# A change to a kernel

A Trainium2 kernel in raw Bass. Each change is traced through the code before it is run; then its result is given, and at the end why.

## The inputs

The reference program's inputs, by name, type and shape:

~~~text
x: float32 [2, 256, 64, 64]
L0_conv_w_qkv: float32 [768, 256]
L0_conv_w_proj: float32 [256, 256]
L1_conv_g_w: float32 [256, 256]
L1_conv_g_b: float32 [256]
L1_conv_theta_w: float32 [64, 64]
L1_conv_theta_b: float32 [64]
L1_conv_phi_w: float32 [64, 192]
L1_conv_phi_b: float32 [64]
L1_conv_W_w: float32 [256, 256]
L1_conv_W_b: float32 [256]
L1_conv_bn_gamma: float32 [256]
L1_conv_bn_beta: float32 [256]
L1_conv_bn_mean: float32 [256]
L1_conv_bn_var: float32 [256]
~~~

## The kernel

This version passes the check below. Parts that the changes do not touch are left out, as marked.

~~~python
from collections import namedtuple
from contextlib import ExitStack
import concourse.bass as bass
from concourse import mybir
ALU = mybir.AluOpType
ACT = mybir.ActivationFunctionType
AX = mybir.AxisListType
F32 = mybir.dt.float32
F16 = mybir.dt.float16
BF16 = mybir.dt.bfloat16
I32 = mybir.dt.int32
B, C, H, W = 2, 256, 64, 64
N = H * W
CT = C // 128
HEADS, D = 8, 32
G = 4
NG = HEADS // G
CH = 512
NC = N // CH
JT = N // 128
CM = C // 4
M = N // 4
MT = M // 128
# ... lines 24 to 29 left out
PS = 1024.0
WS = 256.0
YS = 1.0 / (QS * WS)
# ... lines 33 to 39 stand in the diff
UNITS = NC * JT * G
GROUPS = -(-UNITS // GROUP)
def group_size(k):
    return min(GROUP, UNITS - k * GROUP)
def exps_through(c, j):
    return ((c * JT + j) * G + G - 1) // GROUP + 1
def adds_through(j):
    return max(1, sum(1 for t in SUM_V if t <= j) - 1)
# ... lines 48 to 55 left out
SIDES = [("g", c, k) for c in range(NC) for k in range(CT)] + [("gt", m, 0) for m in range(MT)]
# ... lines 57 to 64 left out
KB = 1024
def conv_seq(nc, x, wqkv, wproj, gw, tw, pw, ww, vectors, biases, out, r_dram, r1_dram):
    x_v = x.rearrange("b (t p) n -> b p t n", p=128)
    out_v = out.rearrange("b (t p) n -> b p t n", p=128)
    with ExitStack() as root:
# ... lines 70 to 73 left out
        def sb(ctx, name, shape, dt=F32):
            return ctx.enter_context(nc.sbuf_tensor(unique(name), shape, dt))
        def sem(ctx, name):
            return ctx.enter_context(nc.semaphore(unique(name)))
        scores6 = root.enter_context(nc.psum_tensor("scores6", [128, 6 * CH], F32))
        bank = [scores6[:, i * 3 * CH:(i + 1) * 3 * CH] for i in range(2)]
        psOL = root.enter_context(nc.psum_tensor("psOL", [128, 2 * CH], F32))
        psO, psL = psOL[:, 0:CH], psOL[:, CH:2 * CH]
# ... lines 82 to 88 stand in the diff
        sA = sb(root, "sA", [128, CT, 4])
        ident = sb(root, "ident", [128, 128])
# ... lines 91 to 128 stand in the diff
        s_w = sem(root, "s_w")
        s_zero = sem(root, "s_zero")
        s_sp = sem(root, "s_sp")
        s_id = sem(root, "s_id")
        s_hd = sem(root, "s_hd")
        s_cw = sem(root, "s_cw")
        s_sq0 = sem(root, "s_sq0")
        s_bn = sem(root, "s_bn")
# ... lines 137 to 144 stand in the diff
                 (pw_sb[:, 1, :], pw[128 - CM:, :])]
        LOADED = 16 * (len(loads) + len(small))
        SPREAD = 2 + 16 * 2 * G
        once = [s_wq, s_wqs, s_w, s_zero, s_sp, s_id, s_hd, s_cw, s_sq0, s_bn, s_clean, s_past] + s_x
        def load_x(sp, b, c):
            cs = slice(c * CH, (c + 1) * CH)
# ... lines 151 to 154 left out
                def _(pool):
                    for s in sems[0::5]:
                        pool.sem_clear(s)
                @block.vector
                def _(dve):
                    for s in sems[1::5]:
                        dve.sem_clear(s)
                @block.scalar
                def _(act):
                    for s in sems[2::5]:
                        act.sem_clear(s)
                @block.tensor
                def _(pe):
                    for s in sems[3::5]:
                        pe.sem_clear(s)
                @block.sync
                def _(sp):
                    for s in sems[4::5]:
                        sp.sem_clear(s)
# ... lines 174 to 236 left out
        def projection(g):
            s_mm = sem(root, f"s_mm_{g}")
            s_ev = sem(root, f"s_ev_{g}")
            s_hi = sem(root, f"s_hi_{g}")
            s_xh = sem(root, f"s_xh_{g}")
            s_xl = sem(root, f"s_xl_{g}")
            s_sq = sem(root, f"s_sqr_{g}")
# ... lines 244 to 252 stand in the diff
                def unit(c, k):
                    w = 3 * c + k
                    if w >= 6:
                        pe.wait_ge(s_ev, c - 1)
# ... lines 257 to 286 left out
            def scalar(act, loaded, room, q_free):
# ... lines 288 to 295 left out
                for c in range(NC):
                    if c + 1 < NC:
                        high(c + 1)
                    act.wait_ge(s_mm, 2 * c + 2)
# ... lines 300 to 306 stand in the diff
                        act.wait_ge(s_nx, max(1, c - 2))
                    act.wait_ge(s_hi, c + 1)
                    nc.scalar.activation(sq[c % 2], staged[c % 2][:, :, 0, :], ACT.Square).then_inc(s_sq, 1)
                    act.wait_ge(s_vm, c + 1)
                    nc.scalar.activation(V[:, 4 * c:4 * c + 4, :].rearrange("p j n -> p (j n)"), slot(3 * c + 2),
                                         ACT.Copy, scale=1.0 / (QS * WS)).then_inc(s_ve, 1)
            def vector(dve, between):
# ... lines 314 to 326 left out
                for c in range(NC):
# ... lines 328 to 330 left out
                    nc.vector.scalar_tensor_tensor(out=staged[c % 2][:, :, 1, :], in0=both_units(c), scalar=1.0 / WS,
                                                   in1=staged[c % 2][:, :, 0, :], op0=ALU.mult, op1=ALU.subtract
                                                   ).then_inc(s_ev, 1)
                    if c >= 2:
                        largest(c - 1)
# ... lines 336 to 361 stand in the diff
            s_pv = sem(root, f"s_pv_{g}")
            s_add = sem(root, f"s_add_{g}")
            s_sum = sem(root, f"s_sum_{g}")
            s_o_free = sem(root, f"s_o_free_{g}")
            s_l_free = sem(root, f"s_l_free_{g}")
            s_out = sem(root, f"s_out_{g}")
            s_inv = sem(root, f"s_inv_{g}")
            s_r = sem(root, f"s_ri_{g}")
# ... lines 370 to 391 stand in the diff
                    for i in range(group_size(k)):
# ... lines 393 to 401 stand in the diff
                            last = nc.tensor.matmul(bank[k % 2][m * D:(m + 1) * D, i * CH:(i + 1) * CH],
                                                    KS[0:3 * D, h, j * 128 + m * D:j * 128 + (m + 1) * D],
                                                    QS2[c % 2][0:3 * D, h, :], start=True, stop=True)
                    last.then_inc(s_ready, 1)
# ... lines 406 to 427 left out
                for k in range(GROUPS):
# ... lines 429 to 431 left out
                    if k == 0:
                        pe.wait_ge(s_nx, NC)
                        nc.tensor.matmul(guard, heads[:], top, start=True, stop=True).then_inc(s_tr, 1)
                    if k == 2:
                        pe.wait_ge(s_b, 2)
# ... lines 437 to 446 stand in the diff
                        if odd or at + 1 == end:
                            values(n, odd * CH // 2, (odd + 1) * CH // 2)
                            at += 1
                        else:
# ... lines 451 to 458 stand in the diff
                if j in SUM_D:
                    for k in range(2):
                        act.wait_ge(s_dma[k], 16 * (c * len(SUM_D) + SUM_D.index(j) + 1))
                else:
                    act.wait_ge(s_add, c * ADDS + adds_through(j))
            def room(act):
                for m in range(NC * JT - RING // G, NC * JT - RING // G + 2):
                    slot_free(act, m)
            def scalar(act):
# ... lines 468 to 478 stand in the diff
                    nc.scalar.activation(P[:, u % RING:u % RING + size, :],
                                         bank[k % 2][:, 0:size * CH].rearrange("p (u n) -> p u n", n=CH),
# ... lines 481 to 487 stand in the diff
                    dve.wait_ge(s_out, 16 * c)
                elif ahead:
                    dve.wait_ge(ahead.signals["out"], 16 * NC)
                nc.vector.tensor_copy(L[:], both(c)).then_inc(s_l_free, 1)
            def vector(dve, at, room):
                dve.wait_ge(s_tr, 1)
                nc.vector.tensor_reduce(bound[:, 0:1], guard, AX.X, ALU.max).then_inc(s_b, 1)
                dve.wait_ge(s_b, 1)
                nc.vector.tensor_tensor(bound[:, 2:3], bound[:, 0:1], bound[:, 0:1], ALU.mult).then_inc(s_b, 1)
                dve.wait_ge(s_tr, 2)
                nc.vector.tensor_reduce(worst[:, at:at + 1], guard[0:1, 0:128], AX.X, ALU.max).then_inc(s_b, 1)
                if room:
# ... lines 500 to 506 stand in the diff
                        r = (c * JT + j) * G % RING
                        new = acc[c % 2]
                        if n == 0:
                            r0 = (c * JT + SUM_V[0]) * G % RING
# ... lines 511 to 514 left out
                        if j == JT - 1:
                            nc.vector.tensor_tensor(new[:, 0:2, :], old[:, 0:2, :], P[:, r:r + 2, :], ALU.add)
                            output_out(dve, c)
                            nc.vector.tensor_tensor(new[:, 2:G, :], old[:, 2:G, :], P[:, r + 2:r + G, :], ALU.add
# ... lines 519 to 525 stand in the diff
                sums_out(dve, NC - 1)
            def gpsimd(pool, clean):
                for c in range(NC):
                    if c == 2 and clean:
                        pool.wait_ge(s_out, 16)
                        clean(pool)
                    for i, j in enumerate(SUM_D):
# ... lines 533 to 545 stand in the diff
                                nc.gpsimd.dma_start(dst, src, accum_op=ALU.add).then_inc(s_dma[k], 16)
# ... lines 547 to 584 stand in the diff
            Gp = view(SECOND_AT + 16 * KB, (1, CT, M))[:, 0]
            keys = view(SECOND_AT + 24 * KB, (1, 2, CH // 4))[0:CM, 0]
            pooled = view(SECOND_AT + 25 * KB, (1, 2, CH // 4))[:, 0]
            ww_sb = view(SECOND_AT + 26 * KB, (1, CT, C))[:, 0]
# ... lines 589 to 591 left out
            l1 = view(SECOND_AT + 29 * KB + 128, (1, 1, JT))[:, 0, 0]
            stat = view(SECOND_AT + 29 * KB + 256, (1, 2, JT))[:, 0]
            m16 = view(SECOND_AT + 29 * KB + 512, (1, 1, JT), F16)[:, 0, 0]
            TA = view(LATE, (1, 1, N), F16)[:, 0, 0]
            TB = view(LATE + 8 * KB, (1, 1, N), F16)[:, 0, 0]
            PA = view(LATE + 16 * KB, (1, 1, M), F16)[:, 0, 0]
            PB = view(LATE + 18 * KB, (1, 1, M), F16)[:, 0, 0]
            GTh = view(LATE + 20 * KB, (1, MT, C), F16)[:, 0]
            GTl = view(LATE + 24 * KB, (1, MT, C), F16)[:, 0]
            z = view(LATE + 28 * KB, (1, 2, CH))[:, 0]
            res = view(LATE + 32 * KB, (1, 2, CH))[:, 0]
            Rb = [junk[:, k, :].rearrange("p (g n) -> p g n", n=CH) for k in range(2)] + [z, res]
            s_ww = sem(root, "s_ww")
            s_back = sem(root, "s_back")
            s_rec = sem(root, "s_rec")
            s_rc = [sem(root, f"s_rc{k}") for k in range(3)]
# ... lines 608 to 613 stand in the diff
            s_yl = sem(root, "s_yl")
            s_pad = sem(root, "s_pad1")
            s_tp = sem(root, "s_tp")
            s_th = sem(root, "s_th")
            s_hi = sem(root, "s_hi1")
            s_lo = sem(root, "s_lo1")
            s_pool = sem(root, "s_pool")
            s_ph = sem(root, "s_ph")
# ... lines 622 to 633 left out
            s_tr = sem(root, "s_tr")
# ... lines 635 to 641 left out
            s_y = sem(root, "s_y")
            s_yf = sem(root, "s_yf")
            s_res = sem(root, "s_res")
            s_st = sem(root, "s_st1")
            ROWS = [0, 1, NC - 1, NC]
# ... lines 647 to 649 left out
            HALF = JT // 2
# ... lines 651 to 679 left out
            def tensor(pe, b, between):
                def broadcast(c):
# ... lines 682 to 686 left out
                    for g in range(NG):
                        rows = slice(32 * g, 32 * g + G)
                        last = nc.tensor.matmul(spread_to(c)[:, g * CH:(g + 1) * CH], spread[rows, :],
                                                Rr[rows, c * CH:(c + 1) * CH], start=True, stop=True)
                    last.then_inc(s_bc, 1)
                def project(c, t):
                    u = CT * c + t
                    pe.wait_ge(s_norm, c + 1)
                    if u >= 4:
# ... lines 696 to 702 stand in the diff
                    if c >= 2:
                        pe.wait_ge(s_th, c - 1)
                        pe.wait_ge(s_pool, c - 1)
# ... lines 706 to 710 left out
                def side(s):
# ... lines 712 to 723 left out
                    elif kind == "gt":
                        pe.wait_ge(s_gp, CT * x + CT)
                        for t in range(CT):
                            last = nc.tensor.matmul(side_bank(s)[:, 0:C], Gp[:, t, x * 128:(x + 1) * 128],
                                                    ww_sb[:, t, :], start=(t == 0), stop=(t == CT - 1))
                    else:
                        pe.wait_ge(s_mb, HALF)
                        last = nc.tensor.transpose(side_bank(s)[0:HALF, 0:128], stat[:, 0, 0:HALF], ident[:, :])
                    last.then_inc(s_side, 1)
# ... lines 733 to 738 stand in the diff
                if between:
                    keep_busy(slot(0), 6)
# ... lines 741 to 897 left out
            def results(dve, c):
                ns = bass.ds(c * CH, CH)
                for t in range(CT):
                    dve.wait_ge(s_y, c * 2 + t + 5)
                    nc.vector.scalar_tensor_tensor(
                        out=z[:, t, :], in0=psOL[:, t * CH:(t + 1) * CH], scalar=sA[:, t, 3:4],
                        in1=R1[:, ns], op0=ALU.mult, op1=ALU.mult).then_inc(s_yf, 1)
                    dve.wait_ge(s_yf, c * 2 + t + 3)
                    dve.wait_ge(s_st, c * 32 + 16 * (t + 1))
                    nc.vector.scalar_tensor_tensor(
                        out=res[:, t, :], in0=z[:, t, :], scalar=sA[:, t, 2:3],
# ... lines 909 to 915 stand in the diff
                    else:
# ... lines 917 to 923 stand in the diff
                    dve.wait_ge(s_mm, u + 1)
                    nc.vector.tensor_tensor(X[:, t, cs], X[:, t, cs], slot(u % 4), ALU.add).then_inc(s_ev, 1)
                def low(u):
                    c, t = divmod(u, CT)
                    cs = slice(c * CH, (c + 1) * CH)
# ... lines 929 to 1053 left out
            def sync(sp, b, dram, following):
                def rows(k):
                    cs = slice(ROWS[k] * CH, ROWS[k + 1] * CH)
                    for g in range(NG):
                        sp.dma_start(Rr[32 * g:32 * g + G, cs], r_dram[dram, g * G:(g + 1) * G, cs]).then_inc(s_rc[k], 16)
                if b is not None:
# ... lines 1060 to 1065 stand in the diff
                sp.wait_ge(s_back, 16 * NG)
                rows(2)
                for n in range(len(BUFFERS), len(BY_DMA)):
                    sp.wait_ge(s_norm, BY_DMA[n - len(BUFFERS)] + 1)
# ... lines 1070 to 1081 left out
                for c in range(NC):
                    for t in range(CT):
                        sp.wait_ge(s_res, c * 2 + t + 1)
                        sp.dma_start(out_v[dram, :, t, c * CH:(c + 1) * CH], res[:, t, :]).then_inc(s_st, 16)
# ... lines 1086 to 1100 stand in the diff
        for g in range(NG):
            attend.append(attention(g, project[g], attend[-1] if attend else None))
        layer1 = second_layer(attend[-1], [a.signals["out"] for a in attend])
        first_sems = [s for p in project + attend for s in p.sems]
# ... lines 1105 to 1113 left out
        with nc.Block() as block:
            @block.tensor
            def _(pe):
                pe.wait_ge(s_hd, 2)
                pe.wait_ge(s_wqs, 2)
                for b in range(B):
                    if b:
                        pe.wait_ge(s_clean, CLEAN * b - 1)
                        pe.sem_inc(s_past, 1)
                    project[0].tensor(pe, None)
                    attend[0].tensor(pe, (layer1.signals["yf"], CT * NC + 2) if b else None)
                    project[1].tensor(pe, attend[0].tensor_end)
                    attend[1].tensor(pe, (attend[0].signals["l_free"], NC))
                    if b:
                        pe.wait_ge(s_clean, CLEAN * b)
                        pe.sem_inc(s_past, 1)
                    layer1.tensor(pe, b, attend[1].tensor_end)
# ... lines 1131 to 1171 left out
            def _(pool):
                gpsimd_setup(pool)
                for b in range(B):
                    attend[0].gpsimd(pool, clean_second if b else None)
                    attend[1].gpsimd(pool, None)
                    layer1.gpsimd(pool, b, clean_first if b + 1 < B else None)
            @block.sync
            def _(sp):
                sync_setup(sp)
                for b in range(B):
                    if b:
                        sp.wait_ge(s_clean, CLEAN * b - 1)
                        sp.sem_inc(s_past, 1)
                    project[0].sync(sp)
                    attend[0].sync(sp, b)
                    if b:
# ... lines 1188 to 1196 stand in the diff
                    with nc.Block() as block:
                        @block.tensor
                        def _(pe):
                            project[g].tensor(pe, None)
                        @block.scalar
                        def _(act):
                            project[g].scalar(act, 16 if g == 0 else None, None, None)
                        @block.vector
                        def _(dve):
                            project[g].vector(dve, None)
                        @block.sync
                        def _(sp):
                            if g == 0:
                                for c in range(NC):
# ... lines 1211 to 1217 stand in the diff
                        Kst = view(RING_AT + 8 * KB, (1, 1, N), F16)[:, 0, 0]
                        Pg = view(RING_AT + 16 * KB, (1, 2, CH))[:, 0]
                        rec = view(RING_AT + 20 * KB, (1, 1, CH))[:, 0, 0]
# ... lines 1221 to 1232 left out
                        for h in range(G):
                            rows = slice(h * D, (h + 1) * D)
                            with nc.Block() as block:
                                @block.gpsimd
                                def _(pool):
                                    pool.sem_inc(s_m, 1)
                                @block.vector
                                def _(dve):
                                    nc.vector.memset(Qst[96:128, :], 0.0)
                                    nc.vector.memset(Kst[96:128, :], 0.0).then_inc(s_set, 1)
                                    dve.wait_ge(s_set, 1)
                                    nc.vector.memset(Kst[96:97, :], MW)
                                    nc.vector.memset(L[:], 1.0)
                                    nc.vector.memset(Ls[:, g, NC - 1, :], 1.0)
                                    nc.vector.memset(one, 1.0).then_inc(s_set, 1)
                                    with dve.Fori(0, JT) as it:
                                        for k in range(2):
                                            dve.wait_ge(s_s, it * 2 + k + 1)
                                            nc.vector.tensor_reduce(mp[:, bass.ds(it, 1), k], scores6[:, 0:4 * CH],
                                                                    AX.X, ALU.max).then_inc(s_m, 1)
                                    dve.wait_ge(s_m, 2 * JT + 1)
                                    nc.vector.tensor_reduce(mcol[:, :], mp, AX.X, ALU.max).then_inc(s_t, 1)
                                @block.tensor
                                def _(pe):
                                    pe.wait_ge(s_set, 2)
                                    pe.wait_ge(s_st, 16 * 5)
                                    with pe.Fori(0, JT) as it:
                                        for k in range(2):
                                            pe.wait_ge(s_m, it * 2 + k + 1)
                                            for c in range(4):
                                                last = nc.tensor.matmul(
                                                    scores6[:, c * CH:(c + 1) * CH], Qst[0:96, bass.ds(it * 128, 128)],
                                                    Kst[0:96, (4 * k + c) * CH:(4 * k + c + 1) * CH], start=True, stop=True)
                                            last.then_inc(s_s, 1)
                                    pe.wait_ge(s_t, 1)
                                    nc.tensor.transpose(psL[0:JT, 0:128], mcol[:, :], ident[:, :]).then_inc(s_t, 1)
                                @block.scalar
                                def _(act):
                                    act.wait_ge(s_t, 2)
                                    nc.scalar.mul(mrow[:, :], psL[0:JT, 0:128], -1.0 / MW).then_inc(s_t, 1)
# ... lines 1273 to 1279 stand in the diff
                                                 ).then_inc(s_st, 16)
                                    sp.wait_ge(s_t, 3)
                                    sp.dma_start(Qst[96:97, :], mrow[:, :]).then_inc(s_st, 16)
                                    sp.wait_ge(s_st, 16 * 6)
                            end_phase([s_st, s_set, s_s, s_m, s_t])
                            with nc.Block() as block:
                                @block.gpsimd
                                def _(pool):
                                    pool.sem_inc(s_t, 2)
                                    pool.sem_inc(s_p, 2)
# ... lines 1290 to 1306 left out
                                def _(act):
                                    with act.Fori(0, NC) as c:
                                        for j in range(JT):
                                            act.wait_ge(s_s, c * JT + j + 1)
                                            act.wait_ge(s_t, c * JT + j + 1)
                                            nc.scalar.activation(Pg[:, j % 2, :], scores6[:, (j % 2) * CH:(j % 2 + 1) * CH],
                                                                 ACT.Exp, scale=SCORE).then_inc(s_p, 1)
                                @block.vector
                                def _(dve):
                                    dve.sem_inc(s_o, 1)
                                    with dve.Fori(0, NC) as c:
# ... lines 1318 to 1327 stand in the diff
                        layer1.tensor(pe, None, None)
                    @block.scalar
                    def _(act):
                        layer1.scalar(act, None)
                    @block.vector
                    def _(dve):
                        layer1.vector(dve, None, None)
                        layer1.vector_end(dve)
                    @block.gpsimd
                    def _(pool):
# ... lines 1338 to 1343 stand in the diff
                        layer1.sync(sp, None, b, None)
                end_phase(layer1.sems + [a.signals["out"] for a in attend])
# ... lines 1346 to 1354 left out
    def stacked(*names):
        return _np.stack([_np.asarray(inputs[f"L1_conv_{name}"]) for name in names], axis=1)
# ... lines 1357 to 1372 left out
~~~

## The check

Each version is built for the chip and then run in the instruction-level simulator with its race detector on. The run must end, and the outputs must be finite and agree with the reference within bounds. A version can fail by a data race, a semaphore race, a deadlock, NaN or inf, wrong values, a read of memory that it has not written, or a refusal by the build. The simulator fills memory that was never written with NaN and refuses most reads of bytes that still belong to an earlier tile.

## Change 1, to the kernel above

~~~diff
--- before.py
+++ after.py
@@ -33,7 +33,7 @@
 LIMIT = 60.0
 SCORE = 1.0 / (QS * QS * float(D) ** 0.5)
 GROUP = 3
-RING = 24
+RING = 36
 SUM_D = [2, 6, 9, 13, 16, 20, 23, 27]
 SUM_V = [j for j in range(JT) if j not in SUM_D]
 ADDS = len(SUM_V) - 1
@@ -82,7 +82,6 @@
         def slot(i):
             return scores6[:, (i % 6) * CH:(i % 6 + 1) * CH]
         wq = [sb(root, f"wq_{n}", [128, CT, 3 * C], F16) for n in ("hi", "lo")]
-        wp_sb = sb(root, "wp_sb", [128, CT, C])
         cw = [sb(root, f"cw_{n}", [128, CT, CM + CM + C], F16) for n in ("hi", "lo")]
         col = sb(root, "col", [128, CT, 8])
         tb_sb = sb(root, "tb_sb", [CM, 2])
@@ -91,38 +90,43 @@
         ones = sb(root, "ones", [128, D])
         spread = sb(root, "spread", [64, 128])
         X = sb(root, "X", [128, CT, N])
-        O = sb(root, "O", [128, CT, N])
         heads = sb(root, "heads", [128, 128], BF16)
         worst = sb(root, "worst", [1, B * NG + 1])
         safe = sb(root, "safe", [1, 1], I32)
         L = sb(root, "L", [128, CH])
         Ls = sb(root, "Ls", [128, NG, NC, LP])
         bound = sb(root, "bound", [128, 4])
-        arena = sb(root, "arena", [128, 32 * KB])
+        arena = sb(root, "arena", [128, 162 * KB // 4])
         def view(at, shape, dt=F32):
             size = 4 if dt == F32 else 2
             flat = arena[:, at // 4:(at + size * shape[0] * shape[1] * shape[2]) // 4]
             flat = flat if dt == F32 else flat.bitcast(dt)
             return flat.rearrange("p (a b c) -> p a b c", b=shape[1], c=shape[2])
-        SECOND_AT = 48 * KB
         RING_AT = 56 * KB
-        LATE = 82 * KB
         SUMS_AT = RING_AT + 2 * KB * RING
+        SECOND_AT = 56 * KB
+        LATE = 88 * KB
+        OUT_AT = 24 * KB
         KS = view(0, (1, G, N), F16)[:, 0]
         QS2 = [view(32 * KB + 4 * KB * k, (1, G, CH), F16)[:, 0] for k in range(2)]
         V = view(40 * KB, (1, JT, G * D))[:, 0]
-        Xl = view(RING_AT, (1, CT, N), F16)[:, 0]
-        sq = [view(RING_AT + 16 * KB + 2 * KB * k, (1, 2, CH), BF16)[:, 0] for k in range(2)]
-        most = view(RING_AT + 20 * KB, (1, 2, CH), BF16)[:, 0]
-        top = view(RING_AT + 22 * KB, (1, 1, CH), BF16)[:, 0, 0]
-        staged = [view(RING_AT + 24 * KB + 4 * KB * k, (2, 2, CH), F16) for k in range(2)]
+        sq = [view(RING_AT + 24 * KB + 2 * KB * k, (1, 2, CH), BF16)[:, 0] for k in range(2)]
+        most = view(RING_AT + 28 * KB, (1, 2, CH), BF16)[:, 0]
+        top = view(RING_AT + 30 * KB, (1, 1, CH), BF16)[:, 0, 0]
         Xh = view(RING_AT + 32 * KB, (1, CT, N), F16)[:, 0]
+        Xl = view(RING_AT + 48 * KB, (1, CT, N), F16)[:, 0]
+        staged = [view(RING_AT + 64 * KB + 4 * KB * k, (2, 2, CH), F16) for k in range(2)]
         P = view(RING_AT, (1, RING, CH))[:, 0]
         acc = [view(SUMS_AT + 8 * KB * k, (1, G, CH))[:, 0] for k in range(2)]
-        accD = view(SUMS_AT + 16 * KB, (1, G, CH))[:, 0]
+        accD = [view(SUMS_AT + 16 * KB + 8 * KB * k, (1, G, CH))[:, 0] for k in range(2)]
+        Ost = view(SUMS_AT + 32 * KB, (1, 1, CH))[:, 0, 0]
+        wp_sb = view(16 * KB, (1, CT, C))[:, 0]
+        OUT_OF = [2, 0, 1, 3, 4, 5, 6, 7]
+        O = [view(OUT_AT + 4 * KB * OUT_OF[c], (1, NG, CH))[:, 0] for c in range(NC)]
         wq32 = view(SUMS_AT, (1, CT, 3 * C))[:, 0]
         cw32 = view(SUMS_AT + 8 * KB, (1, CT, CM + CM + C))[:, 0]
-        q_dram = nc.dram_tensor("q_parts", (2, 128, N), F16, kind="Internal").ap()
+        qk_dram = nc.dram_tensor("qk_parts", (4, 128, N), F16, kind="Internal").ap()
+        o_dram = nc.dram_tensor("att_out", (NG, 128, N), F32, kind="Internal").ap()
         tw_sb, pw_sb, gw_sb = cw32[:, 0, 0:CM], cw32[:, :, CM:2 * CM], cw32[:, :, 2 * CM:]
         s_wq = sem(root, "s_wq")
         s_wqs = sem(root, "s_wqs")
@@ -137,8 +141,7 @@
         s_clean = sem(root, "s_clean")
         s_past = sem(root, "s_past")
         s_x = [sem(root, f"s_x{c}") for c in range(NC)]
-        loads = [(wp_sb[:], wproj.rearrange("(t p) o -> p t o", p=128)),
-                 (gw_sb, gw.rearrange("(t p) o -> p t o", p=128)),
+        loads = [(gw_sb, gw.rearrange("(t p) o -> p t o", p=128)),
                  (col[:, :, 0:6], vectors.rearrange("(t p) k -> p t k", p=128)),
                  (tb_sb[:], biases)]
         small = [(tw_sb[0:CM, :], tw), (pw_sb[CM:128, 0, :], pw[0:128 - CM, :]),
@@ -244,9 +247,10 @@
             s_nx = sem(root, f"s_nx_{g}")
             s_vm = sem(root, f"s_vm_{g}")
             s_ve = sem(root, f"s_ve_{g}")
-            s_st = [sem(root, f"s_stacked{k}_{g}") for k in range(2)]
+            s_st = [sem(root, f"s_staged{k}_{g}") for k in range(2)]
+            s_k = [sem(root, f"s_stacked{k}_{g}") for k in range(2)]
             def stacked(c):
-                return 16 * (1 + 6 * G + (1 + 3 * G) * (c // 2))
+                return 48 * (2 + c // 2)
             def both_units(c):
                 return scores6[:, 3 * c % 6 * CH:(3 * c % 6 + 2) * CH].rearrange("p (k n) -> p k n", n=CH)
             def tensor(pe, between):
@@ -300,7 +304,7 @@
                     if c == 0 and q_free:
                         act.wait_ge(*q_free)
                     if c >= 2:
-                        act.wait_ge(s_st[c % 2], stacked(c - 2))
+                        act.wait_ge(s_st[c % 2], 16 * (c // 2))
                     nc.scalar.activation(staged[c % 2][:, :, 0, :], both_units(c), ACT.Copy, scale=1.0 / WS
                                          ).then_inc(s_hi, 1)
                     if c >= 2:
@@ -336,26 +340,31 @@
                 largest(NC - 1)
                 dve.wait_ge(s_nx, NC - 1)
                 nc.vector.tensor_tensor(top, most[:, 0, :], most[:, 1, :], ALU.max).then_inc(s_nx, 1)
+            def stack(sp, dst, first, order, cs, signal):
+                for r, part in enumerate(order):
+                    src = qk_dram[first + part, :, cs].rearrange("(h d) n -> d h n", d=D)
+                    sp.dma_start(dst[r * D:(r + 1) * D], src).then_inc(signal, 16)
+            def stack_queries(sp, c, signal):
+                stack(sp, QS2[c % 2], 0, (0, 1, 0), slice(c * CH, (c + 1) * CH), signal)
             def sync(sp):
-                for c in range(NC):
-                    cs = slice(c * CH, (c + 1) * CH)
-                    sp.wait_ge(s_ev, c + 1)
-                    for h in range(G):
-                        heads_rows = slice(h * D, (h + 1) * D)
-                        for r, part in enumerate((0, 0, 1)):
-                            sp.dma_start(KS[r * D:(r + 1) * D, h, cs], staged[c % 2][heads_rows, 1, part, :]
-                                         ).then_inc(s_st[c % 2], 16)
-                        if c < 2:
-                            for r, part in enumerate((0, 1, 0)):
-                                sp.dma_start(QS2[c][r * D:(r + 1) * D, h, :], staged[c][heads_rows, 0, part, :]
-                                             ).then_inc(s_st[c], 16)
-                    sp.dma_start(q_dram[:, :, cs].rearrange("s p n -> p s n"), staged[c % 2][:, 0, :, :]
-                                 ).then_inc(s_st[c % 2], 16)
-            sems = [s_mm, s_ev, s_hi, s_xh, s_xl, s_sq, s_nx, s_vm, s_ve] + s_st
-            signals = dict(ev=s_ev, ve=s_ve, nx=s_nx, st=s_st, stacked=stacked)
+                for c in range(NC + 1):
+                    if c < NC:
+                        sp.wait_ge(s_ev, c + 1)
+                        sp.dma_start(qk_dram[:, :, c * CH:(c + 1) * CH].rearrange("k p n -> p k n"),
+                                     staged[c % 2].rearrange("p a b n -> p (a b) n")).then_inc(s_st[c % 2], 16)
+                    if c:
+                        d = c - 1
+                        ds = slice(d * CH, (d + 1) * CH)
+                        sp.wait_ge(s_st[d % 2], 16 * (d // 2 + 1))
+                        stack(sp, KS[:, :, ds], 2, (0, 0, 1), ds, s_k[d % 2])
+                        if d < 2:
+                            stack_queries(sp, d, s_k[d])
+            sems = [s_mm, s_ev, s_hi, s_xh, s_xl, s_sq, s_nx, s_vm, s_ve] + s_st + s_k
+            signals = dict(ev=s_ev, ve=s_ve, nx=s_nx, st=s_st, k=s_k, stacked=stacked, queries=stack_queries)
             return Part(tensor, None, scalar, vector, None, None, sync, sems, signals)
         def attention(g, ready_for, ahead):
-            s_ev, s_ve, s_nx, s_st, stacked = (ready_for.signals[n] for n in ("ev", "ve", "nx", "st", "stacked"))
+            s_ev, s_ve, s_nx, s_st, s_k = (ready_for.signals[n] for n in ("ev", "ve", "nx", "st", "k"))
+            stacked, stack_queries = ready_for.signals["stacked"], ready_for.signals["queries"]
             s_dma = [sem(root, f"s_dma{k}_{g}") for k in range(2)]
             s_ready = sem(root, f"s_ready_{g}")
             s_exp = sem(root, f"s_exp_{g}")
@@ -370,22 +379,23 @@
             s_b = sem(root, f"s_b_{g}")
             s_tr = sem(root, f"s_tr0_{g}")
             s_q = [sem(root, f"s_q{k}_{g}") for k in range(2)]
+            s_ost = sem(root, f"s_ost_{g}")
             guard = psL
             def both(c):
                 return (psO, psL)[c % 2]
             def sums_of_acc(pe, c):
+                pe.wait_ge(s_o_free, c + 1)
                 pe.wait_ge(s_add, (c + 1) * ADDS)
                 for h in range(G):
                     last = nc.tensor.matmul(both(c)[h * D:(h + 1) * D, :], ones[:], acc[c % 2][:, h, :],
-                                            start=False, stop=True)
+                                            start=True, stop=False)
                 last.then_inc(s_sum, 1)
             def sums_of_dma(pe, c):
-                pe.wait_ge(s_o_free, c + 1)
                 for k in range(2):
                     pe.wait_ge(s_dma[k], 16 * len(SUM_D) * (c + 1))
                 for h in range(G):
-                    last = nc.tensor.matmul(both(c)[h * D:(h + 1) * D, :], ones[:], accD[:, h, :],
-                                            start=True, stop=False)
+                    last = nc.tensor.matmul(both(c)[h * D:(h + 1) * D, :], ones[:], accD[c % 2][:, h, :],
+                                            start=False, stop=True)
                 last.then_inc(s_sum, 1)
             def tensor(pe, free):
                 def scores(k):
@@ -393,9 +403,9 @@
                         n, h = divmod(k * GROUP + i, G)
                         c, j = divmod(n, JT)
                         if h == 0 and c == 0 and j % 4 == 0:
-                            pe.wait_ge(s_st[j // 4 % 2], stacked(j // 4))
+                            pe.wait_ge(s_k[j // 4 % 2], stacked(j // 4))
                         if h == 0 and j == 0 and c == 1:
-                            pe.wait_ge(s_st[1], stacked(1))
+                            pe.wait_ge(s_k[1], stacked(1))
                         if h == 0 and j == 0 and c >= 2:
                             pe.wait_ge(s_q[c % 2], 48 * (c // 2))
                         for m in range(4):
@@ -437,10 +447,10 @@
                         pe.wait_ge(s_id, 2)
                         nc.tensor.transpose(guard[0:1, 0:128], bound[:, 2:3], ident[:, :]).then_inc(s_tr, 1)
                     for c in range(NC - 1):
-                        if k == exps_through(c, JT - 1) + 3:
+                        if k == exps_through(c, JT - 1) + 5:
+                            sums_of_acc(pe, c)
+                        if k == exps_through(c, JT - 1) + 9:
                             sums_of_dma(pe, c)
-                        if k == exps_through(c, JT - 1) + 6:
-                            sums_of_acc(pe, c)
                     at, end = halves_by(k - 1) if k else 0, halves_by(k)
                     while at < end:
                         n, odd = divmod(at, 2)
@@ -451,8 +461,8 @@
                             values(n, 0, CH)
                             at += 2
             def tensor_end(pe):
+                sums_of_acc(pe, NC - 1)
                 sums_of_dma(pe, NC - 1)
-                sums_of_acc(pe, NC - 1)
             def slot_free(act, m):
                 c, j = divmod(m, JT)
                 act.wait_ge(s_pv, m + 1)
@@ -468,11 +478,9 @@
                 for k in range(GROUPS):
                     u, size = k * GROUP, group_size(k)
                     act.wait_ge(s_ready, k + 1)
-                    if u == 6:
-                        act.wait_ge(s_nx, NC)
-                    if u == 12:
-                        for c in (NC - 2, NC - 1):
-                            act.wait_ge(s_st[c % 2], stacked(c))
+                    if u == 30:
+                        for k2 in range(2):
+                            act.wait_ge(s_st[k2], 16 * NC // 2)
                     for m in range(u, u + size):
                         if m % G == 0 and m >= RING:
                             slot_free(act, (m - RING) // G)
@@ -481,7 +489,11 @@
                                          ACT.Exp, scale=SCORE).then_inc(s_exp, 1)
             def output_out(dve, c):
                 dve.wait_ge(s_pv, (c + 1) * JT)
-                nc.vector.tensor_copy(O[:, g, c * CH:(c + 1) * CH], both(c)).then_inc(s_o_free, 1)
+                if c:
+                    dve.wait_ge(s_ost, 16 * c)
+                elif ahead:
+                    dve.wait_ge(ahead.signals["ost"], 16 * NC)
+                nc.vector.tensor_copy(Ost, both(c)).then_inc(s_o_free, 1)
             def sums_out(dve, c):
                 dve.wait_ge(s_sum, (c + 1) * 2)
                 if c:
@@ -500,7 +512,7 @@
                     dve.wait_ge(*room)
                 for c in range(NC):
                     for n in range(ADDS):
-                        if n == 5 and c:
+                        if n == 7 and c:
                             sums_out(dve, c - 1)
                         j = SUM_V[n + 1]
                         dve.wait_ge(s_exp, exps_through(c, j))
@@ -519,7 +531,7 @@
                                                     ).then_inc(s_add, 1)
                         else:
                             nc.vector.tensor_tensor(new, old, P[:, r:r + G, :], ALU.add).then_inc(s_add, 1)
-                        if n == ADDS // 2 and c:
+                        if n == 14 and c:
                             dve.wait_ge(s_out, 16 * c)
                             nc.vector.reciprocal(Ls[:, g, c - 1:c, :], Ls[:, g, c - 1:c, :]).then_inc(s_inv, 1)
             def vector_end(dve):
@@ -533,13 +545,15 @@
                         for k in range(2):
                             r = (c * JT + j) * G % RING + 2 * k
                             src = P[:, r:r + 2, :].rearrange("p h n -> p (h n)")
-                            dst = accD[:, 2 * k:2 * k + 2, :].rearrange("p h n -> p (h n)")
+                            dst = accD[c % 2][:, 2 * k:2 * k + 2, :].rearrange("p h n -> p (h n)")
                             pool.wait_ge(s_exp, exps_through(c, j))
                             if i == 0:
                                 if c:
-                                    pool.wait_ge(s_sum, c * 2 - 1)
+                                    pool.wait_ge(s_dma[k], 16 * len(SUM_D) * c)
+                                if c >= 2:
+                                    pool.wait_ge(s_sum, (c - 1) * 2)
                                 elif ahead:
-                                    pool.wait_ge(ahead.signals["sum"], NC * 2 - 1)
+                                    pool.wait_ge(ahead.signals["sum"], (NC - 1 + c) * 2)
                                 nc.gpsimd.dma_start(dst, src).then_inc(s_dma[k], 16)
                             else:
                                 pool.wait_ge(s_dma[k], 16 * (c * len(SUM_D) + i))
@@ -547,38 +561,38 @@
                 for k in range(2):
                     pool.wait_ge(s_dma[k], 16 * NC * len(SUM_D))
                 pool.dma_reset(range(s_dma[0].num, s_dma[1].num + 1))
-            def sync(sp, b, following=None):
+            def sync(sp, b, early=None, following=None):
                 for c in range(NC):
+                    cs = slice(c * CH, (c + 1) * CH)
                     if c == NC - 1:
                         sp.wait_ge(s_r, 16 * (NC - 1))
-                    if c == NC - 1 and following:
+                    if c == NC - 1 and early:
+                        sp.wait_ge(s_ready, exps_through(NC - 2, JT - 1))
+                        early(sp)
                         sp.wait_ge(s_ready, GROUPS)
                         following(sp)
+                    if c + 2 < NC:
+                        sp.wait_ge(s_ready, exps_through(c, JT - 1))
+                        stack_queries(sp, c + 2, s_q[c % 2])
+                    sp.wait_ge(s_o_free, c + 1)
+                    sp.dma_start(o_dram[g, :, cs], Ost).then_inc(s_ost, 16)
                     sp.wait_ge(s_l_free, c + 1)
                     sp.dma_start(Ls[:, g, c:c + 1, :], L[0:128:D, :]).then_inc(s_out, 16)
-                    if c + 2 < NC:
-                        cs = slice((c + 2) * CH, (c + 3) * CH)
-                        sp.wait_ge(s_ready, exps_through(c, JT - 1))
-                        sp.wait_ge(s_st[c % 2], stacked(c + 2))
-                        for r, part in enumerate((0, 1, 0)):
-                            sp.dma_start(QS2[c % 2][r * D:(r + 1) * D, :, :],
-                                         q_dram[part, :, cs].rearrange("(h d) n -> d h n", d=D)
-                                         ).then_inc(s_q[c % 2], 16)
                     if c < NC - 1:
                         sp.wait_ge(s_inv, c + 1)
-                        sp.dma_start(r_dram[b, g * G:(g + 1) * G, c * CH:(c + 1) * CH], Ls[:, g, c:c + 1, :]
+                        sp.dma_start(r_dram[b, g * G:(g + 1) * G, cs], Ls[:, g, c:c + 1, :]
                                      ).then_inc(s_r, 16)
-            sems = [s_ready, s_exp, s_pv, s_add, s_sum, s_o_free, s_l_free, s_out, s_inv, s_r, s_b, s_tr] + s_dma + s_q
-            signals = dict(out=s_out, sum=s_sum, ready=s_ready, exp=s_exp, l_free=s_l_free, r=s_r, room=room)
+            sems = [s_ready, s_exp, s_pv, s_add, s_sum, s_o_free, s_l_free, s_out, s_inv, s_r, s_b, s_tr, s_ost] + s_dma + s_q
+            signals = dict(out=s_out, sum=s_sum, ready=s_ready, exp=s_exp, l_free=s_l_free, r=s_r, room=room, ost=s_ost)
             return Part(tensor, tensor_end, scalar, vector, vector_end, gpsimd, sync, sems, signals)
         def second_layer(behind, homes):
             R1 = view(0, (1, 1, N))[:, 0, 0]
             Rr = R1[0:64, :]
-            Yh = view(16 * KB, (1, CT, N), F16)[:, 0]
-            Yl = view(32 * KB, (1, CT, N), F16)[:, 0]
-            Ph = view(16 * KB, (2, MT, CH), F16)
-            Pl = view(32 * KB, (2, MT, CH), F16)
-            P32 = O[:].rearrange("p t (m n) -> p t m n", n=CH)
+            Yh = view(LATE + 36 * KB, (1, CT, N), F16)[:, 0]
+            Yl = view(LATE + 52 * KB, (1, CT, N), F16)[:, 0]
+            Ph = view(LATE + 36 * KB, (2, MT, CH), F16)
+            Pl = view(LATE + 52 * KB, (2, MT, CH), F16)
+            P32 = view(OUT_AT, (2, MT, CH))
             junk = view(SECOND_AT, (1, 2, M))[:, 0]
             th = view(SECOND_AT + 8 * KB, (1, 2, CH))[0:CM, 0]
             ph = view(SECOND_AT + 12 * KB, (1, 1, M))[0:CM, 0, 0]
@@ -608,6 +622,8 @@
             s_bc = sem(root, "s_bc")
             s_rb = [sem(root, f"s_rb{k}") for k in BUFFERS]
             s_norm = sem(root, "s_norm")
+            s_wp = sem(root, "s_wp")
+            s_oin = [sem(root, f"s_oin{k}") for k in range(4)]
             s_mm = sem(root, "s_mm1")
             s_ev = sem(root, "s_ev1")
             s_yh = sem(root, "s_yh")
@@ -696,7 +712,7 @@
                         pe.wait_ge(s_ev, u - 3)
                     for k in range(CT):
                         last = nc.tensor.matmul(slot(u % 4), wp_sb[:, k, t * 128:(t + 1) * 128],
-                                                O[:, k, c * CH:(c + 1) * CH], start=(k == 0), stop=(k == CT - 1))
+                                                O[c][:, k, :], start=(k == 0), stop=(k == CT - 1))
                     last.then_inc(s_mm, 1)
                 def theta_phi(c):
                     pe.wait_ge(s_yl, CT * c + CT)
@@ -733,6 +749,7 @@
                 if b == 0:
                     pe.wait_ge(s_sp, SPREAD)
                     pe.wait_ge(s_cw, 2)
+                pe.wait_ge(s_wp, 16)
                 if between:
                     pe.wait_ge(behind.signals["exp"], GROUPS)
                 broadcast(0)
@@ -909,7 +926,7 @@
                         in1=X[:, t, ns], op0=ALU.add, op1=ALU.add).then_inc(s_res, 1)
             def vector(dve, b, between):
                 def normalise(c):
-                    cs = slice(c * CH, (c + 1) * CH)
+                    dve.wait_ge(s_oin[c % 4], 16 * (c // 4 + 1))
                     if c in BY_PE:
                         dve.wait_ge(s_bc, BY_PE.index(c) + 1)
                         inverse = spread_to(c).rearrange("p (g n) -> p g n", n=CH)
@@ -917,7 +934,7 @@
                         turn, k = divmod(BY_DMA.index(c), len(BUFFERS))
                         dve.wait_ge(s_rb[k], 16 * NG * (turn + 1))
                         inverse = Rb[k]
-                    nc.vector.tensor_tensor(O[:, :, cs], O[:, :, cs], inverse, ALU.mult).then_inc(s_norm, 1)
+                    nc.vector.tensor_tensor(O[c], O[c], inverse, ALU.mult).then_inc(s_norm, 1)
                 def residual(u):
                     c, t = divmod(u, CT)
                     cs = slice(c * CH, (c + 1) * CH)
@@ -1060,6 +1077,11 @@
                     sp.wait_ge(behind.signals["l_free"], NC)
                 for n in BUFFERS:
                     spread_rows(sp, dram, n)
+                if b is not None:
+                    sp.wait_ge(behind.signals["ost"], 16 * NC)
+                for c in range(4, NC):
+                    sp.wait_ge(s_oin[c % 4], 16)
+                    output_in(sp, c)
                 sp.wait_ge(s_rec, 1)
                 for g in range(NG):
                     sp.dma_start(r_dram[dram, g * G:(g + 1) * G, N - CH:N], Ls[:, g, NC - 1, :]).then_inc(s_back, 16)
@@ -1086,15 +1108,24 @@
                     if following is not None:
                         load_x(sp, following, c)
                 sp.wait_ge(s_st, 16 * (CT * NC + 1))
+            def output_in(sp, c):
+                sp.dma_start(O[c], o_dram[:, :, c * CH:(c + 1) * CH].rearrange("g p n -> p g n")).then_inc(s_oin[c % 4], 16)
+            def first_out(sp, stored):
+                for s_ost, n in stored:
+                    sp.wait_ge(s_ost, 16 * n)
+                output_in(sp, 0)
             def rows_ahead(sp, dram):
+                sp.dma_start(wp_sb, wproj.rearrange("(t p) o -> p t o", p=128)).then_inc(s_wp, 16)
+                for c in range(1, 4):
+                    output_in(sp, c)
                 for k in range(2):
                     cs = slice(ROWS[k] * CH, ROWS[k + 1] * CH)
                     for g in range(NG):
                         sp.dma_start(Rr[32 * g:32 * g + G, cs], r_dram[dram, g * G:(g + 1) * G, cs]).then_inc(s_rc[k], 16)
-            sems = [s_ww, s_back, s_rec, s_bc, s_norm, s_mm, s_ev, s_yh, s_yl, s_pad, s_tp, s_th, s_hi, s_lo, s_pool, s_ph,
+            sems = [s_ww, s_wp, s_back, s_rec, s_bc, s_norm, s_mm, s_ev, s_yh, s_yl, s_pad, s_tp, s_th, s_hi, s_lo, s_pool, s_ph,
                     s_pa, s_pb, s_side, s_free, s_gp, s_gh, s_s0, s_mx, s_m16, s_mb, s_e0, s_n, s_tr, s_t, s_row, s_r1,
-                    s_s, s_e, s_h, s_l, s_y, s_yf, s_res, s_st] + s_rc + s_rb
-            signals = dict(rows=rows_ahead, yf=s_yf, st=s_st)
+                    s_s, s_e, s_h, s_l, s_y, s_yf, s_res, s_st] + s_rc + s_rb + s_oin
+            signals = dict(rows=rows_ahead, first=first_out, yf=s_yf, st=s_st)
             return Part(tensor, None, scalar, vector, vector_end, gpsimd, sync, sems, signals)
         project = [projection(g) for g in range(NG)]
         attend = []
@@ -1188,9 +1219,12 @@
                         sp.wait_ge(s_clean, CLEAN * b)
                         sp.sem_inc(s_past, 1)
                     project[1].sync(sp)
-                    attend[1].sync(sp, b, lambda sp: layer1.signals["rows"](sp, b))
+                    attend[1].sync(sp, b, lambda sp: layer1.signals["first"](sp, [(attend[0].signals["ost"], NC),
+                                                                                   (attend[1].signals["ost"], NC - 1)]),
+                                   lambda sp: layer1.signals["rows"](sp, b))
                     layer1.sync(sp, b, b, b + 1 if b + 1 < B else None)
         end_phase(once + first_sems + layer1.sems)
+        O_all = view(SUMS_AT, (1, NG, N))[:, 0]
         def general(b):
             with ExitStack():
                 for g in range(NG):
@@ -1211,7 +1245,7 @@
                                     load_x(sp, b, c)
                             project[g].sync(sp)
                             for c in (NC - 2, NC - 1):
-                                sp.wait_ge(project[g].signals["st"][c % 2], project[g].signals["stacked"](c))
+                                sp.wait_ge(project[g].signals["k"][c % 2], project[g].signals["stacked"](c))
                     end_phase(project[g].sems + s_x)
                     with ExitStack() as c2:
                         Qst = view(RING_AT, (1, 1, N), F16)[:, 0, 0]
@@ -1273,7 +1307,7 @@
                                 @block.sync
                                 def _(sp):
                                     for r, part in enumerate((0, 1, 0)):
-                                        sp.dma_start(Qst[r * D:(r + 1) * D, :], q_dram[part, rows, :]).then_inc(s_st, 16)
+                                        sp.dma_start(Qst[r * D:(r + 1) * D, :], qk_dram[part, rows, :]).then_inc(s_st, 16)
                                     sp.dma_start(Kst[0:3 * D, :], KS[0:3 * D, h, :]).then_inc(s_st, 16)
                                     sp.wait_ge(s_set, 2)
                                     sp.dma_start(r_dram[b, g * G + h, :].rearrange("(p n) -> p n", p=128), one
@@ -1318,10 +1352,16 @@
                                         dve.wait_ge(s_t, (c + 1) * JT + 2)
                                         nc.vector.reciprocal(rec[rows, :], psL[rows, :]).then_inc(s_rec, 1)
                                         dve.wait_ge(s_rec, c + 1)
-                                        nc.vector.tensor_tensor(O[rows, g, bass.ds(c * CH, CH)], psO[rows, :], rec[rows, :],
+                                        nc.vector.tensor_tensor(O_all[rows, g, bass.ds(c * CH, CH)], psO[rows, :], rec[rows, :],
                                                                 ALU.mult).then_inc(s_o, 1)
                                     dve.wait_ge(s_o, NC + 1)
                             end_phase([s_s, s_t, s_p, s_o, s_rec])
+                with nc.Block() as block:
+                    @block.sync
+                    def _(sp):
+                        sp.dma_start(o_dram.rearrange("g p n -> p g n"), O_all).then_inc(s_x[0], 16)
+                        sp.wait_ge(s_x[0], 16)
+                end_phase(s_x[0:1])
                 with nc.Block() as block:
                     @block.tensor
                     def _(pe):
@@ -1338,6 +1378,7 @@
                         layer1.gpsimd(pool, None, None)
                     @block.sync
                     def _(sp):
+                        layer1.signals["first"](sp, [])
                         layer1.signals["rows"](sp, b)
                         for n in range(NG):
                             sp.dma_start(Ls[:, n, NC - 1, :], L[0:128:D, :]).then_inc(attend[n].signals["out"], 16)
~~~

### Trace

1. The hunks in order.
- RING 24→36. `wp_sb` and `O` leave the root tensors, the arena grows to 162 KB, and the views move (`staged`, `sq`, `Xl`, two `accD`, `Ost`, eight `O[c]`). `qk_dram` and `o_dram` are new.
- The `wproj` load leaves `loads`.
- Projection: `s_k[2]` is new, `stacked(c)` becomes `48 * (2 + c // 2)`, and ACT's staged wait becomes `16 * (c // 2)`. Q/K go to DRAM and are stacked back by SP.
- Attention: `s_ost` is new, the sums are reordered, the `s_nx` wait goes, output passes through `Ost` to `o_dram`, and `accD` waits change.
- Second layer: `s_wp`, `s_oin[4]`, moved `Yh`/`Ph`/`P32`, and `O[c]` fetched back.
- Main and general paths: early/following calls, `O_all`, one store to `o_dram`.

2. Space. The named tensors in bytes per partition are: arena 165888, `wq` 2·3072 = 6144, `cw` 2·1536 = 3072, `X` 32768, `L` 2048, `ident` 512, `spread` 512, `heads` 256, `ones` 128, and about 144 for `col`, `sA`, `tb_sb`, `bound`, `worst` and `safe`. That is about 211472. `Ls` is 2·8·LP·4 = 64·LP. `L[0:128:D, :]` holds 2048 values, so LP is at least 16 if it spans 128 partitions: 1024 bytes, total about 212496. The Trainium skill's SBUF page gives about 208 KiB usable, 212992. LP's definition is left out, so the fit is narrow but not refuted. Inside the arena, `Ost` ends at 128+32+2 = 162 KB and `Yl` at 88+52+16 = 156 KB, both within bounds.

3. Ring against projection scratch. `sq`, `most` and `top` occupy ring offset 24–32 KB, slots 12–15. Does ACT's group at u=12 overwrite them, now that `act.wait_ge(s_nx, NC)` is gone? That group waits `s_ready >= 5`. PE waits `s_nx, NC` and issues the guard matmul at k=0. With two score banks PE cannot have issued group 4 before that point. Matmuls complete in program order by the TensorE page, so group 4's signal follows the read of `top`. `s_nx` at NC also follows the reads of `sq` and `most`. Closed.
`staged` is slots 32–35. The group u=30 covers slots 30–32, and its `s_st >= 16 * NC // 2` = 64 is four stores per parity. Closed.

4. Ring tail against the next projection. `room` now waits for tiles 247 and 248, slots 16–23, which is `Xh`. `staged` overlays tile 251 (1004 mod 36 = 32), and j=27 is in `SUM_D`, so accumulating DMAs read it. PE's `tensor_end` waits for all `s_dma`, but where `between` is called in the projection is left out. This stays open.

5. Staging and its semaphore. SP waits `s_ev, c + 1`, then stores `staged[c % 2]` to `qk_dram`, adding 16 to `s_st[c % 2]`. ACT rewrites that buffer at c=2 after `s_st[0] >= 16`, and at c=6 after 48. The store for chunk 2 needs `s_ev >= 3`, which follows ACT's wait, so each `s_st` level is met by one store only. Closed.

6. Stacking. SP runs `stack(sp, KS[:, :, ds], 2, (0, 0, 1), ds, s_k[d % 2])`, three DMAs adding 48, and for d<2 the queries add another 48. On `s_k[0]`:
- d=0 brings 96.
- d=2 adds 48, making 144.
- d=4 makes 192.
- d=6 makes 240.
`stacked(0)` = 96, `stacked(2)` = 144, `stacked(4)` = 192 and `stacked(6)` = 240. The arithmetic matches.

Question: is d=2's stacking held back until d=0's six DMAs have landed? SP's waits before it are `s_ev >= 3` (and 4, since the loop is one ahead) and `s_st[0] >= 32`. `s_ev` comes from DVE, which follows ACT, and ACT now waits only on `s_st`, the store into DRAM. None of these contains `s_k`. No printed wait on `s_k` precedes the issue of d=2; the first printed ones are in attention's `scores`, after PE's projection.
In the former code ACT waited `s_st[c % 2], stacked(c - 2)` before rewriting `staged`, which did hold chunk c's DMAs behind all of chunk c−2's. That edge left with the change.

7. The consumer. PE at c=0, j=0 does `pe.wait_ge(s_k[0], stacked(0))`, 96. Three DMAs of d=2 may be in flight beside the six of d=0, all adding to `s_k[0]`. Could queue order on SP save it? The Trainium skill's DMA page says completion is not FIFO per issuing engine, and warns that with two DMAs in flight on one semaphore, the later one's early engine completions can fill the earlier wait's count. So 96 may be reached with part of `KS` chunk 0 or `QS2[0]` not landed. The same holds at j=8 (144, with d=4 in flight) and on `s_k[1]` at j=4. Only the last level, 240, needs every increment.
The finding is a wait that increments of different chunks can meet. The unordered read of `KS` is its consequence.

8. Query refills. `s_q[c % 2]` receives 48 for chunk c+2 after `s_ready >= exps_through(c, JT - 1)`. For chunk 4 that point lies beyond chunk 2's scores, which waited for 48. So the levels are separated, and `QS2` is no longer read when it is rewritten.

9. Output path. DVE copies into `Ost` after `s_ost >= 16 * c`, and SP stores after `s_o_free >= c + 1`, so one store is in flight at a time. `sums_of_acc` with `start=True` waits `s_o_free, c + 1` before clearing the bank, and `sums_of_dma` adds after it. `accD[c % 2]` is rewritten at c=2 after `s_sum >= 2`, both sums of chunk 0; with `ahead`, c=0 waits 14, through chunk 6. Closed.

10. Return of outputs. `O[0]` sits at 24+8 = 32 KB, over `QS2[0]`, last used by chunk 6; `early` waits for chunk 6's scores. `O[1..3]` and `wp_sb` lie in `KS`/`QS2[1]` and wait `s_ready, GROUPS`. `O[4..7]` occupy 40–56 KB, over `V`, and wait for all of `ost`. Chunk 4 shares `s_oin[0]` with chunk 0, and `sp.wait_ge(s_oin[c % 4], 16)` stands in front of it: the kind of separation that `s_k` lacks.

11. Weighing. The open places are the narrow space total and the tail of the ring, both resting on unseen lines. The shared `s_k` rests on printed lines, occurs in the first projection and recurs in each one. The forecast is a semaphore race at PE's first `s_k[0] >= 96`. The remaining doubt is whether the detector counts DMAs of one queue as ordered.

Verdict before the run: it fails with a semaphore race (chance of passing: 27 in 100).

### Result

The version failed with a data race.

~~~text
RaceCondition: Single-core race (core 0)
WRITE(arena) without proper synchronization with prior op READ(arena) which is PE instruction #13068, but this WRITE is only synchronized with PE instructions through #13066.
Prior Instruction I-14055 :  PE Matmult out=[dt.float32@psOL_set:[[1024, 128], [1, 512]]] in=[dt.float16@arena_set+67584:[[82944, 128], [1, 512]], dt.float16@arena_set+57344:[[82944, 128], [1, 128]]] start_tensor_calc=False stop_tensor_calc=False tile_size=(128, 128) tile_position=(0, 0) 
Current Instruction I-35811 : DVE TensorScalarPtr wait:S[s_xh_0]>=1 out=[dt.float16@arena_set+53248:[[82944, 128], [4096, 2], [1, 512]]] in=[dt.float32@X_set:[[8192, 128], [4096, 2], [1, 512]], 16, dt.float16@arena_set+45056:[[82944, 128], [4096, 2], [1, 512]]] op0=AluOpType.mult reverse0=False op1=AluOpType.subtract reverse1=False apply_transpose=False is_tensor_scalar_addr=False is_scalar_tensor_tensor=True is_tensor_tensor_scan=False negate_second_output=False  update:S[s_xl_0]++1
~~~

## Trying a fix

In fp16 elements, 53248 is arena byte 104 KB, the start of `Xl`; 57344 is 112 KB, `GTl`; 67584 is 132 KB, `Ph[1]`. DVE writes batch 1's first `Xl` chunk, whose second half is 112 to 113 KB. It is ordered only through PE #13066, while PE #13068 still multiplies `GTl` by `Ph[1]`, likely for chunk 7. The moves of `Xl` from 56 to 104 KB and of `LATE` to 88 KB set it off: the old `Xl` lay below `LATE`. The same slip puts `staged[0]`, 120 to 124 KB, on `res`, whose store may be pending. A repair by moving views alone must leave only operands finished before that product under the first `Xl` chunk, and keep `res` off `staged`. Moving the second-layer views keeps `RING = 36` and adds no wait.

~~~diff
--- before.py
+++ after.py
@@ -589,8 +589,8 @@
             R1 = view(0, (1, 1, N))[:, 0, 0]
             Rr = R1[0:64, :]
-            Yh = view(LATE + 36 * KB, (1, CT, N), F16)[:, 0]
-            Yl = view(LATE + 52 * KB, (1, CT, N), F16)[:, 0]
-            Ph = view(LATE + 36 * KB, (2, MT, CH), F16)
-            Pl = view(LATE + 52 * KB, (2, MT, CH), F16)
+            Yh = view(LATE + 20 * KB, (1, CT, N), F16)[:, 0]
+            Yl = view(LATE + 48 * KB, (1, CT, N), F16)[:, 0]
+            Ph = view(LATE + 20 * KB, (2, MT, CH), F16)
+            Pl = view(LATE + 48 * KB, (2, MT, CH), F16)
             P32 = view(OUT_AT, (2, MT, CH))
             junk = view(SECOND_AT, (1, 2, M))[:, 0]
@@ -611,8 +611,8 @@
             PA = view(LATE + 16 * KB, (1, 1, M), F16)[:, 0, 0]
             PB = view(LATE + 18 * KB, (1, 1, M), F16)[:, 0, 0]
-            GTh = view(LATE + 20 * KB, (1, MT, C), F16)[:, 0]
-            GTl = view(LATE + 24 * KB, (1, MT, C), F16)[:, 0]
-            z = view(LATE + 28 * KB, (1, 2, CH))[:, 0]
-            res = view(LATE + 32 * KB, (1, 2, CH))[:, 0]
+            GTh = view(LATE + 64 * KB, (1, MT, C), F16)[:, 0]
+            GTl = view(LATE + 68 * KB, (1, MT, C), F16)[:, 0]
+            z = view(LATE + 40 * KB, (1, 2, CH))[:, 0]
+            res = view(LATE + 44 * KB, (1, 2, CH))[:, 0]
             Rb = [junk[:, k, :].rearrange("p (g n) -> p g n", n=CH) for k in range(2)] + [z, res]
             s_ww = sem(root, "s_ww")
~~~

`Xl` chunks 0 and 1 now meet `PA` and `Ph[0]`, which should be finished before the last product. `staged[0]` meets `Ph[1]`, and ACT writes it after `s_mm`, behind PE's older reads. `z` and `res` lie at 128 to 136 KB under `acc[0]`, likely guarded by `room`. The views end at 160 KB, inside 162 KB, and stay disjoint. Left-out waits in batch 1, or the shared `s_k`, may still hold a second fault; a pass is somewhat more likely than not. Chance of passing: 66 in 100.

The patched version passed the check.

The run confirms that moving the layer-1 views removes the race, a cure that adds no wait and keeps `RING = 36`; the patched version was not run on a chip. It gives up no printed overlap of work, only free room. The forecast's guard of `acc[0]` by `room` rested on left-out lines, and the `staged[0]` on `res` overlap was never reported by a run, so moving `res` is not proven necessary.

## Why change 1 failed

The rule, from the message, is that an overwrite must be ordered after the earlier read. In the first kernel `Xl` filled 56–72 KB and `GTl` 106–110 KB, so disjoint addresses protected them, and no wait had to. A chip is exposed too: the architecture page says engines run in parallel and synchronize only through semaphores. Whether wrong values result there was not tried.

The trace in hindsight. No step compared layer-1 buffers with the next batch's projection scratch. Step 4 asked only about the ring tail, and step 10 only about `O` and `wp_sb`. The printed addresses sufficed to see the overlap; some of the projection's waits stand in left-out lines, and the message settles that those waits do not order the two. The unfinished tail was hinted at by `attend[0].tensor(pe, (layer1.signals["yf"], CT * NC + 2) if b else None)`, which stands after `project[0].tensor(pe, None)`, and by the separate `layer1.vector_end(dve)`.

Step 11 named only the space total and the ring tail as open, which missed this overlap, and its forecast of a semaphore race was wrong. Steps 6 and 7 were too firm: they gave the wait for `s_st[0]` at 32 no weight for `s_k`. The store of chunk 2 spans 128 partitions, so all 16 engines; it is issued after chunk 0's stacking; and the DMA page says each strongly ordered increment lands after every earlier write from its engine. That likely holds chunk 0's stacking ahead of chunk 2's. The patched version keeps these lines and passed the check, so step 7's finding of a wait that increments of different chunks can meet was not borne out, nor was step 10's remark that `s_k` lacks a separation; the chip was not run.

To carry over. When scratch views in a shared arena move, list byte ranges for each phase and compare the last-used buffers of one batch with the first-written ones of the next, wherever the code lets the two overlap.
